# A change to a kernel

A Trainium2 kernel in raw Bass. Each change is traced through the code before it is run; then its result is given, and at the end why.

## The inputs

From the reference program:

~~~python
kernel_name = 'mk_prb_d4_jaxref_r8_4963f0'
~~~

The reference program's inputs, by name, type and shape:

~~~text
L0_attn_hidden_states: float32 [2, 2048, 128]
L0_attn_in_proj_w: float32 [128, 512]
L0_attn_conv_w: float32 [256, 4]
L0_attn_conv_b: float32 [256]
L0_attn_x_proj_w: float32 [256, 96]
L0_attn_dt_proj_w: float32 [64, 256]
L0_attn_dt_proj_b: float32 [256]
L0_attn_dt_ln_w: float32 [64]
L0_attn_b_ln_w: float32 [16]
L0_attn_c_ln_w: float32 [16]
L0_attn_A_log: float32 [256, 16]
L0_attn_D_skip: float32 [256]
L0_attn_out_proj_w: float32 [256, 128]
L0_attn_input_ln_w: float32 [128]
L0_attn_pre_moe_ln_w: float32 [128]
L0_attn_gate_w: float32 [128, 512]
L0_attn_up_w: float32 [128, 512]
L0_attn_down_w: float32 [512, 128]
L0_ffn_gate_w: float32 [32, 128]
L0_ffn_expert_gate: float32 [32, 64, 128]
L0_ffn_expert_up: float32 [32, 64, 128]
L0_ffn_expert_down: float32 [32, 128, 64]
L0_ffn_shared_gate_w: float32 [64, 128]
L0_ffn_shared_up_w: float32 [64, 128]
L0_ffn_shared_down_w: float32 [128, 64]
L1_attn_attention_mask: int32 [4, 512]
L1_attn_Wk: float32 [128, 128]
L1_attn_bk: float32 [128]
L1_attn_Wka: float32 [128, 128]
L1_attn_bka: float32 [128]
L1_attn_Wv: float32 [128, 128]
L1_attn_bv: float32 [128]
L1_attn_gamma: float32 [128]
L1_attn_beta: float32 [128]
L1_ffn_router_w: float32 [128, 4]
L1_ffn_router_b: float32 [4]
L1_ffn_load_balancer: float32 [4]
L1_ffn_sw_w1: float32 [128, 512]
L1_ffn_sw_w3: float32 [128, 512]
L1_ffn_sw_w2: float32 [512, 128]
L1_ffn_me_eq_w: float32 [128, 128]
L1_ffn_me_eq_b: float32 [128]
L1_ffn_me_wv: float32 [128, 128]
L1_ffn_me_bv: float32 [128]
L1_ffn_me_wo: float32 [128, 128]
L1_ffn_me_bo: float32 [128]
L1_ffn_me_c1w: float32 [128, 256]
L1_ffn_me_c1b: float32 [256]
L1_ffn_me_c2w: float32 [256, 128]
L1_ffn_me_c2b: float32 [128]
L1_ffn_ce_syn_w: float32 [128, 128]
L1_ffn_ce_syn_b: float32 [128]
L1_ffn_ce_wv: float32 [128, 128]
L1_ffn_ce_bv: float32 [128]
L1_ffn_ce_wo: float32 [128, 128]
L1_ffn_ce_bo: float32 [128]
L1_ffn_ce_n1g: float32 [128]
L1_ffn_ce_n1b: float32 [128]
L1_ffn_ce_f1w: float32 [128, 256]
L1_ffn_ce_f1b: float32 [256]
L1_ffn_ce_f2w: float32 [256, 128]
L1_ffn_ce_f2b: float32 [128]
L1_ffn_ce_n2g: float32 [128]
L1_ffn_ce_n2b: float32 [128]
L1_ffn_ce_gen_w: float32 [128, 128]
L1_ffn_ce_gen_b: float32 [128]
L1_ffn_ml_w1: float32 [128, 512]
L1_ffn_ml_b1: float32 [512]
L1_ffn_ml_w2: float32 [512, 128]
L1_ffn_ml_b2: float32 [128]
L2_attn_qkv_w: float32 [384, 128]
L2_attn_proj_w: float32 [128, 128]
L2_attn_proj_b: float32 [128]
L2_attn_curvature: float32 [1, 4, 1, 1]
L2_ffn_weight: float32 [128, 128]
L3_attn_Wq: float32 [128, 128]
L3_attn_bq: float32 [128]
L3_attn_Wk: float32 [128, 128]
L3_attn_bk: float32 [128]
L3_attn_Wv: float32 [128, 128]
L3_attn_bv: float32 [128]
L3_attn_Wo: float32 [128, 128]
L3_attn_bo: float32 [128]
L3_ffn_Wq: float32 [128, 512]
L3_ffn_Wkv: float32 [128, 1024]
L3_ffn_Ws: float32 [128, 8]
L3_ffn_Wo: float32 [8, 64, 128]
L3_ffn_bo: float32 [8, 128]
~~~

## The kernel

This version passes the check below. Parts that the changes do not touch are left out, as marked.

~~~python
from contextlib import ExitStack, contextmanager
import numpy as np
import concourse.bass as bass
from concourse import mybir
F32 = mybir.dt.float32
BF16 = mybir.dt.bfloat16
ALU = mybir.AluOpType
ACT = mybir.ActivationFunctionType
AX = mybir.AxisListType
B, S, D = 2, 2048, 128
T = B * S
CH = 512
NC = T // CH
CPB = S // CH
NT = T // 128
# ... lines 16 to 19 left out
        self.at, n = {}, 0
# ... lines 21 to 70 left out
    def sb(self, name, shape, dt=F32):
        return self.stack.enter_context(self.nc.sbuf_tensor(f"{self.name}_{name}", shape, dt))
    def ps(self, name, shape, dt=F32):
        return self.stack.enter_context(self.nc.psum_tensor(f"{self.name}_{name}", shape, dt))
# ... lines 75 to 77 left out
def wait(eng, sem, value, alone=None):
    eng.wait_ge(sem, value)
    if alone is not None:
        eng.sem_inc(alone, 1)
# ... lines 82 to 111 left out
        ps = sc.ps("ps", [128, NC * CH])
# ... lines 113 to 157 left out
        ps = sc.ps("ps", [128, NC * CH])
        ready, act_done, dve_done = sc.sem("ready"), sc.sem("act_done"), sc.sem("dve_done")
        counts = {"act": 0, "dve": 0}
        before = []
# ... lines 162 to 213 left out
def expert_blocks(nc, name, src, blocks, weights, dst, resid, bias=None):
    nb = len(blocks)
    m = [b["gate"].shape[1] for b in blocks]
    twice = [b.get("up") is not None and b.get("sel") is not None for b in blocks]
    with Scope(nc, name) as sc:
# ... lines 219 to 224 left out
        with nc.Block() as block:
            @block.tensor
            def _(pe):
# ... lines 228 to 233 left out
                with pe.Fori(0, NC) as c:
                    for j, blk in enumerate(blocks):
                        if j >= 2:
                            wait(pe, hid_done, c * nb + (j - 1), pe_waits if m[j] < 128 else None)
                        pe.matmul(g_ps[0:m[j], j % 2, :], blk["gate"], cols(src, c), start=True, stop=True).then_inc(gate_ready, 1)
                        if blk.get("up") is not None:
                            last = pe.matmul(u_ps[0:m[j], j % 2, :], blk["up"], cols(src, c), start=True, stop=True)
                        if blk.get("sel") is not None:
                            last = pe.matmul(w_ps[0:m[j], j % 2, :], blk["sel"], cols(weights, c), start=True, stop=True)
                        last.then_inc(factors_ready, 1)
# ... lines 244 to 247 left out
            def _(act):
                with act.Fori(0, NC) as c:
                    for j, blk in enumerate(blocks):
                        wait(act, gate_ready, c * nb + (j + 1))
                        if j >= 2:
                            wait(act, hid_done, c * nb + (j - 1))
# ... lines 254 to 256 left out
            def _(dve):
                dve.sem_inc(out_free, 1)
                steps = Steps(dve, own)
                with steps.loop(NC, sum(twice) + (bias is not None)) as c:
                    for j, blk in enumerate(blocks):
                        wait(dve, act_done, c * nb + (j + 1))
                        wait(dve, factors_ready, c * nb + (j + 1))
                        if j >= 2:
                            wait(dve, down_done, c * nb + (j - 1))
# ... lines 266 to 271 left out
                    wait(dve, down_done, c * nb + nb)
# ... lines 273 to 303 left out
def split3(nc, name, src, dst, rows, part):
    with Scope(nc, name) as sc:
        hi, r1, mid = sc.sb("hi", [rows, T], BF16), sc.sb("r1", [rows, T]), sc.sb("mid", [rows, T], BF16)
# ... lines 307 to 318 left out
def softplus(nc, pre, tmp):
    with Scope(nc, "softplus") as sc:
        own, ln_done, dve_done = sc.sem("act_step"), sc.sem("ln_done"), sc.sem("dve_done")
        with nc.Block() as block:
# ... lines 323 to 334 left out
            def _(dve):
                for h in range(2):
                    for b in range(B):
                        wait(dve, ln_done, h * B + b + 1)
                        p, t = pre[:, h, b * S:(b + 1) * S], tmp[:, b * S:(b + 1) * S]
                        dve.scalar_tensor_tensor(out=p, in0=p, scalar=0.0, in1=t, op0=ALU.max, op1=ALU.add).then_inc(dve_done, 1)
def selective_scan(nc, dt, xs, zs, bc, bc_sel, A, D_skip, ident):
    NSEG = S // SEG
    with Scope(nc, "scan") as sc:
# ... lines 344 to 357 left out
        with nc.Block() as block:
            @block.tensor
            def _(pe):
# ... lines 361 to 371 left out
                def add_up(g, n, first, last):
                    for k in range(2):
                        wait(pe, hc_ready, u(g, n, k) + 3)
                        if first:
                            wait(pe, y_taken, g * 2 + (k + 1))
                        for q in range(SEG // CH):
                            mm = pe.matmul(y_ps[:, k, q * CH:(q + 1) * CH], ident, hC[:, k, q * CH:(q + 1) * CH],
                                           start=first, stop=last)
                        mm.then_inc(hc_used, 1)
# ... lines 381 to 412 left out
            def _(dve):
                dve.sem_inc(b_used, 1)
                dve.sem_inc(c_copied, 1)
                for credit in (scanned, hc_ready, hc_used, y_taken):
                    dve.sem_inc(credit, 2)
# ... lines 418 to 506 left out
def router_logits(pe, ps, src, w, n, biases=None, ones=None):
    for t in range(NT):
        out = ps[:, t * n:(t + 1) * n]
        last = not biases
        mm = pe.matmul(out, src[:, t * 128:(t + 1) * 128], w, start=True, stop=last)
# ... lines 512 to 524 left out
def spread_weights(nc, name, w, e, wT, ident_b):
    with Scope(nc, name) as sc:
        parts = sc.sb("parts", [128, NT, 3 * e], BF16)
        rest = sc.sb("rest", [128, NT, e])
        ps = sc.ps("ps", [128, T], BF16)
        own, parts_done, turned, copied = sc.sem("dve_step"), sc.sem("parts_done"), sc.sem("turned"), sc.sem("copied")
        per = 8
        with nc.Block() as block:
            @block.vector
            def _(dve):
                steps = Steps(dve, own)
                hi, mid, low = (parts[:, :, q * e:(q + 1) * e] for q in range(3))
# ... lines 537 to 539 left out
                dve.tensor_tensor(low, rest[:, :, :], mid, ALU.subtract).then_inc(parts_done, 1)
# ... lines 541 to 551 left out
def route_groups(nc, src, router, tri, w):
    groups, kept, k = 8, 4, 8
    with Scope(nc, "route0") as sc:
# ... lines 555 to 558 left out
        ps = sc.ps("ps", [128, NT * NE0])
        own, logits_ready, scored = sc.sem("dve_step"), sc.sem("logits_ready"), sc.sem("scored")
        maxed = sc.sem("maxed")
        with nc.Block() as block:
# ... lines 563 to 570 left out
            def _(dve):
# ... lines 572 to 589 left out
                dve.tensor_tensor(w, w, total[:, :, :].to_broadcast([128, NT, NE0]), ALU.mult).then_inc(maxed, 1)
# ... lines 591 to 623 left out
def route_softmax(nc, src, router, biases, ones_row, tri, w):
    with Scope(nc, "route1") as sc:
# ... lines 626 to 628 left out
        ps = sc.ps("ps", [128, NT * NE1])
        own, logits_ready, shifted, exped = sc.sem("dve_step"), sc.sem("logits_ready"), sc.sem("shifted"), sc.sem("exped")
        with nc.Block() as block:
# ... lines 632 to 639 left out
            def _(dve):
# ... lines 641 to 645 left out
                dve.tensor_tensor(rank[:, :, :], logit[:, :, :], top[:, :, :].to_broadcast([128, NT, NE1]),
                                  ALU.subtract).then_inc(shifted, 1)
# ... lines 648 to 652 left out
def weighted_sum(nc, name, x, consts, product, wT):
    n = len(consts) + 1
    with Scope(nc, name) as sc:
# ... lines 656 to 660 left out
        with nc.Block() as block:
# ... lines 662 to 675 left out
            def _(dve):
                dve.sem_inc(done, 1)
# ... lines 678 to 698 left out
        ps = sc.ps("ps", [128, 8, CH])
# ... lines 700 to 746 left out
ST = S // 128
# ... lines 748 to 751 left out
        ps = sc.ps("ps", [128, NT * n])
# ... lines 753 to 766 left out
def head_inputs(nc, xn, W, cos, sin, jobs):
# ... lines 768 to 771 left out
    with Scope(nc, "hi") as sc:
# ... lines 773 to 775 left out
        rest, t_rest = sc.sb("rest", [128, 4, CH]), sc.sb("t_rest", [128, 4, CH])
# ... lines 777 to 786 left out
        with nc.Block() as block:
# ... lines 788 to 803 left out
            def _(act):
# ... lines 805 to 817 left out
                def highs(n):
                    act.wait_ge(scaled, n + 1)
                    act.activation(part(parts, n, 0), a[:, n % 4, :], ACT.Copy).then_inc(high, 1)
                    act.activation(part(t_parts, n, 0), time[:, n % 4, :], ACT.Copy).then_inc(t_high, 1)
                def mids(n):
                    act.wait_ge(rested, n + 1)
                    act.activation(part(parts, n, 1), rest[:, n % 4, :], ACT.Copy).then_inc(mid, 1)
# ... lines 825 to 829 left out
            def _(dve):
# ... lines 831 to 853 left out
                def rests(n):
                    dve.wait_ge(high, n + 1)
                    if n >= 4:
                        dve.wait_ge(low, n - 3)
                    dve.tensor_tensor(rest[:, n % 4, :], a[:, n % 4, :], part(parts, n, 0), ALU.subtract).then_inc(rested, 1)
                def lows(n):
                    dve.wait_ge(mid, n + 1)
                    dve.tensor_tensor(part(parts, n, 2), rest[:, n % 4, :], part(parts, n, 1), ALU.subtract).then_inc(low, 1)
# ... lines 862 to 864 left out
            def _(pool):
                def rests(n):
# ... lines 867 to 869 left out
                    pool.tensor_tensor(t_rest[:, n % 4, :], time[:, n % 4, :], part(t_parts, n, 0), ALU.subtract).then_inc(t_rested, 1)
                def lows(n):
                    pool.wait_ge(t_mid, n + 1)
                    pool.tensor_tensor(part(t_parts, n, 2), t_rest[:, n % 4, :], part(t_parts, n, 1), ALU.subtract).then_inc(t_low, 1)
# ... lines 874 to 886 left out
def store_rows(nc, name, m, n, dram, ident_b, negate):
    with Scope(nc, name) as sc:
        parts, rest = sc.sb("parts", [128, 3, n], BF16), sc.sb("rest", [128, n])
        turned_sb = sc.sb("turned", [128, 3, 2, 128], BF16)
        ps = sc.ps("ps", [128, 3, 2, 128], BF16)
        own, split, turned, copied, stored = (sc.sem(k) for k in ("dve_step", "split", "turned_", "copied", "stored"))
        pieces = [(o, min(128, n - o)) for o in range(0, n, 128)]
        with nc.Block() as block:
            @block.vector
            def _(dve):
# ... lines 897 to 902 left out
                dve.tensor_tensor(parts[:, 2, :], rest[:, :], parts[:, 1, :], ALU.subtract).then_inc(split, 1)
# ... lines 904 to 907 left out
            def _(pe):
                pe.wait_ge(split, 1)
# ... lines 910 to 922 left out
def load_stacks(sp, q_dst, k_dst, qd, kd, head, b, sem, rows=HD, at=0):
# ... lines 924 to 928 left out
def row_extremes(nc, name, loads, rows, heads, m, op, mask, ident_b):
    with Scope(nc, name) as sc:
        q, k = sc.sb("q", [64 + rows, 2, S], BF16), sc.sb("k", [64 + rows, 2, S], BF16)
        mt = sc.sb("mt", [128, 2, ST])
        ps = sc.ps("ps", [128, 2, S])
# ... lines 934 to 937 left out
        with nc.Block() as block:
# ... lines 939 to 947 left out
            def _(pe):
                pe.sem_inc(scored, 2 * ST)
# ... lines 950 to 965 left out
            def _(dve):
                dve.sem_inc(reduced, 2)
                with dve.Fori(0, B * pairs) as hp:
                    for p in range(2):
                        for i in range(ST):
                            dve.wait_ge(scored, (hp * 2 + p) * ST + (i + 1 + 2 * ST))
                            n = (i + 1) * 128
                            dve.tensor_reduce(mt[:, p, i:i + 1], ps[:, i % 2, 0:n], AX.X, op).then_inc(reduced, 1)
# ... lines 974 to 977 left out
def causal_pass(nc, name, loads, rows, pairs, head0, values, o_dram, z_dram, mask_b, ident_b, chain=None):
    nh = 2 * len(STEPS)
    SP_RING, P_RING = 3, 4
    with Scope(nc, name) as sc:
# ... lines 982 to 985 left out
        s_ps, o_ps = sc.ps("s_ps", [128, SP_RING, 2, CH]), sc.ps("o_ps", [128, CH])
# ... lines 987 to 989 left out
        alone, sp_waits = sc.sem("pool_waits"), sc.sem("sp_waits")
        n_dma = [0]
        ch = chain(sc, P, s_ps) if chain else None
        with nc.Block() as block:
            @block.sync
            def _(sp):
                with sp.Fori(0, pairs) as hp:
# ... lines 997 to 1003 left out
                    wait(sp, o_copied, hp * CPB + (CPB + 1), sp_waits)
# ... lines 1005 to 1009 left out
                    wait(sp, o_stored, (hp + 1) * 128, sp_waits)
# ... lines 1011 to 1020 left out
            def _(pe):
                pe.sem_inc(summed, nh)
# ... lines 1023 to 1059 left out
            def _(act):
# ... lines 1061 to 1063 left out
                act.sem_inc(exped, SP_RING)
                with act.Fori(0, pairs) as hp:
                    for n in range(nh):
# ... lines 1067 to 1069 left out
                        act.activation(P[:, n % P_RING, :, lo:CH], s_ps[:, n % SP_RING, :, lo:CH], ACT.Exp).then_inc(exped, 1)
            @block.vector
            def _(dve):
                dve.sem_inc(o_copied, 1)
# ... lines 1074 to 1131 left out
def hyperbolic(nc, C, W, qd, kd, qtd, ktd, m_hyp, values, o_dram, z_dram, io, ident_b, masks):
# ... lines 1133 to 1137 left out
    with Scope(nc, "hyp") as sc:
# ... lines 1139 to 1155 left out
        def chain(sc2, P, s_ps):
# ... lines 1157 to 1164 left out
            RING = 3
# ... lines 1166 to 1169 left out
            def pe_part(pe, hp, s_ps):
                for qc in range(CPB):
                    for half in range(2):
                        n = qc * 2 + half
                        if n == 0:
                            pe.wait_ge(freed, hp * (2 * len(STEPS)) + RING)
                        if n >= RING:
                            pe.wait_ge(m_done, hp * 8 + (n - RING + 1))
# ... lines 1178 to 1182 left out
            def dve_part(dve, hp, nh, scored, exped, collect):
                for n in range(8):
                    dve.wait_ge(spread, hp * 8 + (n + 1))
                    dve.tensor_copy(mb[:, n // 2, 2 * (n % 2):2 * (n % 2) + 2, :], s_ps[:, n % RING, :, :]).then_inc(m_done, 1)
                dve.wait_ge(m_done, hp * 8 + 8)
                def clip(n):
# ... lines 1189 to 1191 left out
                    dve.tensor_scalar(a[:, n % 4, :, lo:], s_ps[:, n % RING, :, lo:], least, None, ALU.max).then_inc(freed, 1)
                    dve.wait_ge(freed, hp * nh + (n + 1 + RING))
# ... lines 1194 to 1205 left out
                def shift(n):
# ... lines 1207 to 1209 left out
                    dve.tensor_tensor(u[:, n % 4, :, lo:], u[:, n % 4, :, lo:], mb[:, qc, 2 * half:2 * half + 2, lo:],
                                      ALU.subtract).then_inc(shifted, 1)
                def hide(n):
# ... lines 1213 to 1217 left out
                    else:
                        dve.sem_inc(exped, 1)
# ... lines 1220 to 1235 left out
            def act_part(act, pairs, nh, scored, exped, summed):
                act.sem_inc(exped, RING)
                act.sem_inc(freed, RING)
                act.sem_inc(exp_raw, 4)
# ... lines 1240 to 1269 left out
                        for f, at in ((root, n + 2), (exps, n), (cosh, n + 2), (score, n + 2)):
                            if at < nh:
                                f(hp, at)
                                f(hp, at + 1)
            return dict(load=load_m, pe=pe_part, dve=dve_part, act=act_part, freed=freed)
# ... lines 1275 to 1281 stand in the diff
    N_LOOP = (NHD - FIRST) // LOOP
    with Scope(nc, "cs") as sc:
        q, k = sc.sb("q", [128, 2, S], BF16), sc.sb("k", [128, 2, S], BF16)
        E = sc.sb("E", [128, E_RING, 2, HALF])
        neg, z = sc.sb("neg", [128, 2, G, 2]), sc.sb("z", [128, 2, G, 2])
# ... lines 1287 to 1293 stand in the diff
        summed, r_copied, own, cleared = sc.sem("summed"), sc.sem("r_copied"), sc.sem("dve_step"), sc.sem("cleared")
        sp_waits, alone = sc.sem("sp_waits"), sc.sem("dve_waits")
        n_dma = 4 * NP
        class Segment:
            def __init__(self, it, n_heads):
                self.n, self.it = n_heads, it
                self.head0 = 0 if it is None else FIRST
            def count(self, per_head, n):
                at = self.head0 * per_head + n
                return at if self.it is None else self.it * (LOOP * per_head) + at
# ... lines 1304 to 1307 left out
        def segments(eng, emit):
            emit(Segment(None, FIRST))
            with eng.Fori(0, N_LOOP) as it:
                emit(Segment(it, LOOP))
        with nc.Block() as block:
            @block.sync
            def _(sp):
                def get(it, p):
                    head = it * 2 + p
                    for base in (0, 64):
                        for slot in range(NP):
                            at = slice(base + slot * HD, base + (slot + 1) * HD)
                            for dst, src, stack in ((q, qd, Q_STACK), (k, kd, K_STACK)):
# ... lines 1321 to 1327 stand in the diff
                get(0, 0)
                get(0, 1)
                with sp.Fori(0, NHD // 2 - 1) as it:
                    for p in range(2):
                        wait(sp, scored, (it * 2 + (p + 1)) * (2 * ST), sp_waits)
                        get(it + 1, p)
                        put(it, p)
                for p in range(2):
                    put(NHD // 2 - 1, p)
                for p in range(2):
                    sp.wait_ge(r_stored[p], 16 * (NHD // 2) + 16)
            @block.tensor
            def _(pe):
                def score(seg, t, h):
                    p, i, u = (t // ST) % 2, t % ST, 2 * t + h
                    if i == 0 and h == 0:
                        pe.wait_ge(loaded[p], seg.count(8 * n_dma, (t // ST // 2 + 1) * 16 * n_dma))
                    pe.wait_ge(exped, seg.count(2 * ST, u + 1))
                    for c in range(2):
                        half = slice(64 * c, 64 * c + 64)
                        at = slice((2 * h + c) * CH, (2 * h + c + 1) * CH)
                        mm = pe.matmul(s_ps[:, seg.slot(u, RING, 2), c * CH:(c + 1) * CH], k[half, p, i * 128:(i + 1) * 128],
                                       q[half, p, at], start=True, stop=True)
                    mm.then_inc(scored, 1)
# ... lines 1352 to 1362 stand in the diff
                def emit(seg):
# ... lines 1364 to 1376 stand in the diff
                def emit(seg):
                    for t in seg.tiles():
                        j, g = t % G, (t // G) % 2
                        if seg.it is not None or t >= E_RING:
                            act.wait_ge(summed, seg.count(ST, t - E_RING + 1))
                        for h in range(2):
                            u = 2 * t + h
                            act.wait_ge(maxed, seg.count(2 * ST, u + 1))
                            act.activation(E[:, seg.slot(t, E_RING), h, :], s_ps[:, seg.slot(u, RING, 2), :], ACT.Exp,
                                           bias=neg[:, g, j, h:h + 1], accum_out=z[:, g, j, h:h + 1]).then_inc(exped, 1)
                        if j == G - 1:
                            act.wait_ge(gap_ready, seg.count(ST // G, t // G + 1))
                            act.activation(gap[:, :, :], gap[:, :, :], ACT.Exp).then_inc(gap_exped, 1)
                segments(act, emit)
            @block.vector
            def _(dve):
# ... lines 1393 to 1399 stand in the diff
                PER_GROUP = 4
                def gaps(seg, t):
                    g = (t // G) % 2
                    steps(dve.tensor_reduce(low[:, :, 0], neg[:, g, :, :], AX.X, ALU.min))
                    if seg.it is not None or t >= G:
                        dve.wait_ge(w_ready, seg.count(ST // G, t // G))
                    dve.tensor_tensor(gap[:, :, :], low[:, :, :].to_broadcast([128, G, 2]), neg[:, g, :, :],
                                      ALU.subtract).then_inc(gap_ready, 1)
                def weights(seg, t):
                    g = (t // G) % 2
                    dve.wait_ge(gap_exped, seg.count(ST // G, t // G + 1))
                    steps(dve.tensor_tensor(z[:, g, :, :], z[:, g, :, :], gap[:, :, :], ALU.mult))
                    steps(dve.tensor_reduce(total[:, :, 0], z[:, g, :, :], AX.X, ALU.add))
                    steps(dve.reciprocal(total[:, :, :], total[:, :, :]))
                    if seg.it is not None or t >= 2 * G:
                        dve.wait_ge(summed, seg.count(ST, t // G * G - G))
                    dve.tensor_tensor(w[:, g, :, :], gap[:, :, :], total[:, :, :].to_broadcast([128, G, 2]),
                                      ALU.mult).then_inc(w_ready, 1)
                def collect(seg, e):
# ... lines 1419 to 1425 stand in the diff
                        for t in seg.tiles():
                            for h in range(2):
                                u, j, g = 2 * t + h, t % G, (t // G) % 2
                                dve.wait_ge(scored, seg.count(2 * ST, u + 1))
                                dve.tensor_reduce(neg[:, g, j, h:h + 1], s_ps[:, seg.slot(u, RING, 2), :], AX.X, ALU.max,
                                                  negate=True).then_inc(maxed, 1)
                                if j == G - 1 and h == 1:
                                    wait(dve, maxed, seg.count(2 * ST, u + 1), alone)
# ... lines 1434 to 1440 stand in the diff
                        assert steps.k == PER_GROUP * groups - 3, steps.k
                    else:
                        steps.base, steps.k = seg.it * (PER_GROUP * groups) + (PER_GROUP * FIRST * ST // G - 3), 0
                        done()
                        assert steps.k == PER_GROUP * groups, steps.k
                segments(dve, emit)
                steps.base, steps.k = PER_GROUP * (NHD * ST // G) - 3, 0
                last = Segment(N_LOOP - 1, LOOP)
                weights(last, LOOP * ST - 1)
                collect(last, LOOP - 1)
def embed_attention(nc, x, xn, C, W, io):
    with Scope(nc, "l3a") as sc:
# ... lines 1453 to 1466 left out
        load(nc, "load_r", [(r[c * HD:(c + 1) * HD, :].rearrange("x (e t) -> x e t", t=128),
                             spread[c].unsqueeze(0).to_broadcast([HD, NT, 128])) for c in range(16)])
# ... lines 1469 to 1474 left out
        ps = sc.ps("ps", [128, NT * NH3])
# ... lines 1476 to 1490 left out
def start_output(nc, x, s, bo, ident, acc):
    with Scope(nc, "start") as sc:
        sT = sc.sb("sT", [NH3, 2, 4, 128])
        s_ps, a_ps = sc.ps("s_ps", [128, 2, CH]), sc.ps("a_ps", [128, 2, 4, 128])
        turned, turned_sb, added, copied = sc.sem("turned"), sc.sem("turned_sb"), sc.sem("added"), sc.sem("copied")
        with nc.Block() as block:
            @block.tensor
            def _(pe):
                for q in range(NT // 4):
                    if q >= 2:
                        pe.wait_ge(turned_sb, q - 1)
                    for t in range(4):
                        mm = pe.transpose(s_ps[0:NH3, q % 2, t * 128:(t + 1) * 128], s[:, 4 * q + t, :], ident)
# ... lines 1504 to 1513 left out
            def _(dve):
                for q in range(NT // 4):
# ... lines 1516 to 1518 left out
                    dve.tensor_copy(sT[:, q % 2, :, :].rearrange("p t n -> p (t n)"), s_ps[0:NH3, q % 2, :]).then_inc(turned_sb, 1)
                    dve.wait_ge(added, q + 1)
                    dve.tensor_copy(acc[:, 4 * q:4 * q + 4, :], a_ps[:, q % 2, :, :]).then_inc(copied, 1)
def dense_attention(nc, qd, kd, vd, s, wo2, ident, acc):
    QUADS, UNITS, AHEAD = 2 * CPB, 8, 11
    N = QUADS * UNITS
    with Scope(nc, "da") as sc:
        q, k = sc.sb("q", [128, 2, S]), sc.sb("k", [128, 2, S])
        v = sc.sb("v", [128, 2, ST, DH3])
        P = sc.sb("P", [128, 4, 2, CH])
        mx, neg = sc.sb("mx", [128, 4, 2]), sc.sb("neg", [128, 4])
        high, mid, rest = sc.sb("high", [128, 4], BF16), sc.sb("mid", [128, 4], BF16), sc.sb("rest", [128, 4])
        nb = sc.sb("nb", [128, 4, 2, 64])
        rows, ones_b = sc.sb("rows", [128, 2, CH], BF16), sc.sb("ones_b", [128, 128], BF16)
        ones_f = sc.sb("ones_f", [128, 2])
        psum, zs = sc.sb("psum", [128, 2, CH]), sc.sb("zs", [128, 2, CH])
        rz, w = sc.sb("rz", [128, 4]), sc.sb("w", [128, 2, 4])
        o_sb = sc.sb("o_sb", [128, 2, CH])
        m_ps, s_ps = sc.ps("m_ps", [128, 2, CH]), sc.ps("s_ps", [128, 2, 2, CH])
        o_ps, x_ps = sc.ps("o_ps", [128, CH]), sc.ps("x_ps", [128, CH])
        loaded, cleared = [sc.sem("loaded0"), sc.sem("loaded1")], sc.sem("cleared")
        max_scored, max_reduced = sc.sem("max_scored"), sc.sem("max_reduced")
        neg_ready, turned, rowed = sc.sem("neg_ready"), sc.sem("turned"), sc.sem("rowed")
# ... lines 1542 to 1544 left out
        own, alone, sp_waits, pool_waits = sc.sem("dve_step"), sc.sem("dve_waits"), sc.sem("sp_waits"), sc.sem("pool_waits")
# ... lines 1546 to 1553 left out
        def before(it, quad):
            return (it, quad - 1) if quad else (it - 1, QUADS - 1)
        with nc.Block() as block:
            @block.sync
            def _(sp):
# ... lines 1559 to 1567 left out
                with sp.Fori(0, NH3 - 1) as it:
                    for p in range(2):
                        wait(sp, weighed, it * N + (p + 1) * (N // 2), sp_waits)
                        get(it + 1, p)
            @block.tensor
            def _(pe):
                def maxima(it, g):
                    p, quad, i, h = g // (N // 2), g // UNITS, g % UNITS // 2, g % 2
# ... lines 1576 to 1580 left out
                    for c in range(2):
                        mm = pe.matmul(m_ps[:, c, :], q[half(c), p, tile * 128:(tile + 1) * 128],
                                       k[half(c), p, (2 * h + c) * CH:(2 * h + c + 1) * CH], start=True, stop=True)
                    mm.then_inc(max_scored, 1)
                def score(it, g):
                    p, quad, u = g // (N // 2), g // UNITS, g % UNITS
                    if not (isinstance(it, int) and it * N + g < 2):
                        pe.wait_ge(exped, it * N + (g - 1))
                    if u == 0:
                        pe.wait_ge(rowed, it * QUADS + (quad + 1))
                    for c in range(2):
                        kt = 2 * u + c
                        pe.matmul(s_ps[:, g % 2, c, :], k[half(c), p, kt * 128:(kt + 1) * 128],
                                  q[half(c), p, (quad % CPB) * CH:(quad % CPB + 1) * CH], start=True, stop=False)
                    for c in range(2):
                        mm = pe.matmul(s_ps[:, g % 2, c, :], ones_b[half(c), :], rows[half(c), quad % 2, :], start=False, stop=True)
                    mm.then_inc(scored, 1)
                def weigh(it, g):
                    p, quad, u = g // (N // 2), g // UNITS, g % UNITS
                    pe.wait_ge(exped, it * N + (g + 1))
                    if u == 0 and not (isinstance(it, int) and it * QUADS + quad == 0):
                        pe.wait_ge(o_copied, it * QUADS + quad)
                    for c in range(2):
                        mm = pe.matmul(o_ps[half(c), :], v[:, p, 2 * u + c, :], P[:, g % 4, c, :], start=(u == 0), stop=(u == UNITS - 1))
                    mm.then_inc(weighed, 1)
                def turn(it, quad):
                    pe.wait_ge(neg_ready, it * QUADS + (quad + 1))
                    if not (isinstance(it, int) and it * QUADS + quad < 2):
                        pe.wait_ge(y_added, it * QUADS + (quad - 1))
                    for t in range(4):
                        mm = pe.transpose(x_ps[:, t * 128:(t + 1) * 128], nb[:, t, :, :].rearrange("p c n -> p (c n)"), ident)
                    mm.then_inc(turned, 1)
                def z_sums(it, quad):
                    pe.wait_ge(zs_ready, it * QUADS + (quad + 1))
# ... lines 1615 to 1617 left out
                def project(it, quad):
                    pe.wait_ge(z_read, it * QUADS + (quad + 1))
                    pe.wait_ge(o_copied, it * QUADS + (quad + 1))
# ... lines 1621 to 1624 left out
                def emit(it, first, last):
                    if first:
                        pe.wait_ge(cleared, 3)
                        for g in range(UNITS):
                            maxima(it, g)
                        turn(it, 0)
                        score(it, 0)
                        for g in range(UNITS, AHEAD):
                            maxima(it, g)
# ... lines 1634 to 1640 stand in the diff
                        elif not last:
                            maxima(it + 1, g + AHEAD - N)
                        if g + 1 < N:
                            score(it, g + 1)
                        elif not last:
# ... lines 1646 to 1651 left out
                    if last:
                        pe.wait_ge(y_added, it * QUADS + (QUADS - 1))
                        z_sums(it, QUADS - 1)
                        project(it, QUADS - 1)
                heads(pe, emit)
            @block.scalar
            def _(act):
                def exp(it, g):
# ... lines 1660 to 1663 left out
                    act.activation(P[:, g % 4, :, :], s_ps[:, g % 2, :, :], ACT.Exp).then_inc(exped, 1)
                def copy_rows(it, quad):
                    act.wait_ge(turned, it * QUADS + (quad + 1))
                    act.activation(rows[:, quad % 2, :], x_ps[:, :], ACT.Copy).then_inc(rowed, 1)
                def copy_o(it, quad):
                    act.wait_ge(weighed, it * N + (quad + 1) * UNITS)
                    if not (isinstance(it, int) and it * QUADS + quad < 2):
                        act.wait_ge(y_ready, it * QUADS + (quad - 1))
                    act.activation(o_sb[:, quad % 2, :], o_ps[:, :], ACT.Copy).then_inc(o_copied, 1)
                def emit(it, first, last):
                    if first:
                        copy_rows(it, 0)
                    for g in range(N):
                        quad, u = g // UNITS, g % UNITS
# ... lines 1678 to 1684 stand in the diff
                heads(act, emit)
            @block.gpsimd
            def _(pool):
                def emit(it, first, last):
                    for g in range(N):
                        quad, u = g // UNITS, g % UNITS
# ... lines 1691 to 1693 left out
                        if u == 1:
                            if not (first and quad == 0):
                                wait(pool, zs_ready, it * QUADS + quad, pool_waits)
# ... lines 1697 to 1700 left out
                        if u == UNITS - 1:
                            if not (first and quad < 2):
                                pool.wait_ge(z_ready, it * QUADS + (quad - 1))
# ... lines 1704 to 1707 left out
            def _(dve):
                dve.memset(nb[:, :, :, :], 0.0).then_inc(cleared, 1)
                dve.memset(ones_b[:, :], 1.0).then_inc(cleared, 1)
                dve.memset(ones_f[:, :], 1.0).then_inc(cleared, 1)
                dve.wait_ge(cleared, 3)
                steps = Steps(dve, own)
                PER_QUAD = 7
                def maxima(it, g):
                    dve.wait_ge(max_scored, it * N + (g + 1))
                    dve.tensor_reduce(mx[:, g % UNITS // 2, g % 2:g % 2 + 1], m_ps[:, :, :].rearrange("p c n -> p (c n)"), AX.X, ALU.max,
                                      negate=True).then_inc(max_reduced, 1)
                def split(it, quad):
                    wait(dve, max_reduced, it * N + (quad + 1) * UNITS, alone)
                    steps(dve.tensor_reduce(neg[:, :], mx[:, :, :], AX.X, ALU.min))
# ... lines 1722 to 1733 stand in the diff
                    wait(dve, z_read, it * QUADS + (quad + 1), alone)
                    p, first_tile = quad // CPB, (quad // CPB) * ST + (quad % CPB) * 4
                    steps(dve.tensor_tensor(w[:, quad % 2, :].unsqueeze(2), rz[:, :].unsqueeze(2),
                                            s[:, first_tile:first_tile + 4, bass.ds(it, 1)], ALU.mult))
                def add(it, quad):
                    dve.wait_ge(y_ready, it * QUADS + (quad + 1))
# ... lines 1740 to 1745 left out
                def emit(it, first, last):
                    if first:
                        for g in range(AHEAD):
                            maxima(it, g)
                            if g % UNITS == UNITS - 1:
                                split(it, 0)
                    for g in range(N):
                        quad, u = g // UNITS, g % UNITS
# ... lines 1754 to 1766 stand in the diff
                def counted(it, first, last):
                    per = PER_QUAD * QUADS
                    steps.base, steps.k = (0, 0) if first else (it * per + (PER_QUAD - 1 - 1), 0)
                    emit(it, first, last)
                heads(dve, counted)
def project_parts(nc, name, xn, jobs):
    n_stores = 16 * len(jobs[0][3])
    with Scope(nc, name) as sc:
        parts = sc.sb("parts", [128, 2, 3, T], BF16)
        rest = sc.sb("rest", [128, 4, CH])
        ps = sc.ps("ps", [128, 4, CH])
        made, high, rested, mid, low = (sc.sem(n) for n in ("made", "high", "rested", "mid", "low"))
        stored = [sc.sem("stored0"), sc.sem("stored1")]
        steps = [(j, c) for j in range(len(jobs)) for c in range(NC)]
        with nc.Block() as block:
# ... lines 1782 to 1788 left out
            def _(act):
                def middle(n):
                    j, c = steps[n]
                    act.wait_ge(rested, n + 1)
                    act.activation(parts[:, j % 2, 1, c * CH:(c + 1) * CH], rest[:, n % 4, :], ACT.Copy).then_inc(mid, 1)
                for n, (j, c) in enumerate(steps):
# ... lines 1795 to 1797 left out
                    act.activation(parts[:, j % 2, 0, c * CH:(c + 1) * CH], ps[:, n % 4, :],
                                   ACT.Copy if jobs[j][2] is None else ACT.Identity, scale=jobs[j][1],
                                   **({} if jobs[j][2] is None else dict(bias=jobs[j][2]))).then_inc(high, 1)
# ... lines 1801 to 1804 left out
            def _(dve):
                def last(n):
                    j, c = steps[n]
                    dve.wait_ge(mid, n + 1)
                    at = slice(c * CH, (c + 1) * CH)
                    dve.tensor_tensor(parts[:, j % 2, 2, at], rest[:, n % 4, :], parts[:, j % 2, 1, at], ALU.subtract).then_inc(low, 1)
                for n, (j, c) in enumerate(steps):
                    dve.wait_ge(high, n + 1)
# ... lines 1813 to 1815 left out
                    dve.scalar_tensor_tensor(out=rest[:, n % 4, :], in0=ps[:, n % 4, :], scalar=scale if bias is None else bias,
                                             in1=parts[:, j % 2, 0, c * CH:(c + 1) * CH],
                                             op0=ALU.mult if bias is None else ALU.add, op1=ALU.subtract).then_inc(rested, 1)
                    if n >= 2:
                        last(n - 2)
# ... lines 1821 to 1833 left out
def project_values(nc, xn, w, vd):
    G = 8
    with Scope(nc, "pv") as sc:
        V = sc.sb("V", [128, 2, NH3, G, DH3])
        ps = sc.ps("ps", [128, 4, CH])
        made, copied, stored = sc.sem("made"), sc.sem("copied"), [sc.sem("stored0"), sc.sem("stored1")]
        with nc.Block() as block:
# ... lines 1841 to 1856 left out
            def _(sp):
                for g in range(NT // G):
                    sp.wait_ge(copied, G * (g + 1))
                    for h in range(NH3):
                        sp.dma_start(vd[h, :, g * G:(g + 1) * G, :], V[:, g % 2, h, :, :]).then_inc(stored[g % 2], 16)
                for p in range(2):
                    sp.wait_ge(stored[p], 16 * NH3 * (NT // G // 2))
def project_rows(nc, name, xn, jobs):
    steps = [(j, c) for j in range(len(jobs)) for c in range(NC)]
    with Scope(nc, name) as sc:
        out = sc.sb("out", [128, 2, T])
        ps = sc.ps("ps", [128, 4, CH])
# ... lines 1869 to 2069 left out
~~~

## The check

Each version is built for the chip and then run in the instruction-level simulator with its race detector on. The run must end, and the outputs must be finite and agree with the reference within bounds. A version can fail by a data race, a semaphore race, a deadlock, NaN or inf, wrong values, a read of memory that it has not written, or a refusal by the build. The simulator fills memory that was never written with NaN and refuses most reads of bytes that still belong to an earlier tile. The race detector takes semaphore waits and drains, with what follows from them, as order. Queue order serves between TensorE's matmuls and transposes, except in the row-tile case below; on another engine it does not order a compute instruction's write after an earlier compute instruction's read, whatever the distance. It also counts as data races, when nothing orders them, two engines on one PSUM bank and 32-partition quadrant, reads included; two matmuls from different row tiles of one tiling mode into one bank and quadrant; and two Pool instructions in which different Q7 cores both read or both write the same 16 partitions, the cores being counted from each operand's start partition. A wait on an engine's compute instruction covers its earlier compute instructions. Most reads of SBUF or PSUM bytes last written under another tensor's name are refused, padding included.

## Change 1, to the kernel above

~~~diff
--- before.py
+++ after.py
@@ -1275,7 +1275,7 @@
         causal_pass(nc, "hypb", loads, rows, N_HYP // 2, N_DOT, values, o_dram, z_dram, masks["big_kq"], ident_b, chain)
 NH3, DH3, TOP3 = 8, 64, 3
 def column_softmax_sums(nc, qd, kd, r_dram):
-    NHD, G, RING, E_RING = B * 16, 8, 3, 12
+    NHD, G, RING, E_RING, LAG = B * 16, 8, 3, 12, 10
     HALF = S // 2
     rows = NP * HD
     FIRST, LOOP = 2, 6
@@ -1287,7 +1287,7 @@
         low, gap = sc.sb("low", [128, G, 1]), sc.sb("gap", [128, G, 2])
         total, w = sc.sb("total", [128, G, 1]), sc.sb("w", [128, 2, G, 2])
         r_sb = sc.sb("r_sb", [128, 2, CH])
-        s_ps, r_ps = sc.ps("s_ps", [128, RING, HALF]), sc.ps("r_ps", [128, CH])
+        s_ps, r_ps = sc.ps("s_ps", [128, RING, HALF]), sc.ps("r_ps", [128, 2, CH])
         loaded, r_stored = [sc.sem("loaded0"), sc.sem("loaded1")], [sc.sem("r_stored0"), sc.sem("r_stored1")]
         scored, maxed, exped = sc.sem("scored"), sc.sem("maxed"), sc.sem("exped")
         gap_ready, gap_exped, w_ready = sc.sem("gap_ready"), sc.sem("gap_exped"), sc.sem("w_ready")
@@ -1321,7 +1321,7 @@
                                 sp.dma_start(dst[at, p, :], src[stack[slot], :, bass.ds(head, 1), :].rearrange("x e n -> x (e n)"))\
                                   .then_inc(loaded[p], 16)
                 def put(it, p):
-                    wait(sp, r_copied, it * 2 + (p + 2), sp_waits)
+                    wait(sp, r_copied, it * 2 + (p + 1), sp_waits)
                     sp.dma_start(r_dram[bass.ds(it * 2 + p, 1), :].rearrange("e (j n) -> (e j) n", j=4), r_sb[0:128:32, p, :])\
                       .then_inc(r_stored[p], 16)
                 sp.wait_ge(cleared, 2)
@@ -1352,11 +1352,11 @@
                 def add_up(seg, t):
                     i, g = t % ST, (t // G) % 2
                     pe.wait_ge(w_ready, seg.count(ST // G, t // G + 1))
-                    if i == 0:
-                        pe.wait_ge(r_copied, seg.count(1, t // ST + 1))
+                    if i == 0 and (seg.it is not None or t // ST >= 2):
+                        pe.wait_ge(r_copied, seg.count(1, t // ST - 1))
                     for a in range(4):
                         weight = w[:, g, t % G, a // 2:a // 2 + 1].to_broadcast([128, 32])
-                        mm = pe.matmul(r_ps[32 * a:32 * a + 32, :], weight,
+                        mm = pe.matmul(r_ps[32 * a:32 * a + 32, t // ST % 2, :], weight,
                                        E[:, seg.slot(t, E_RING), a // 2, (a % 2) * CH:(a % 2 + 1) * CH],
                                        start=(i == 0), stop=(i == ST - 1))
                     mm.then_inc(summed, 1)
@@ -1364,13 +1364,11 @@
                     for t in seg.tiles():
                         score(seg, t, 0)
                         score(seg, t, 1)
-                        j = t % G
-                        if 3 <= j < 7 and (seg.it is not None or t >= G):
-                            for a in range(2):
-                                add_up(seg, t - j - G + 2 * (j - 3) + a)
+                        if seg.it is not None or t >= LAG:
+                            add_up(seg, t - LAG)
                 segments(pe, emit)
                 last = Segment(N_LOOP - 1, LOOP)
-                for t in range(LOOP * ST - G, LOOP * ST):
+                for t in range(LOOP * ST - LAG, LOOP * ST):
                     add_up(last, t)
             @block.scalar
             def _(act):
@@ -1393,7 +1391,6 @@
                 dve.memset(q[:, :, :], 0.0).then_inc(cleared, 1)
                 dve.memset(k[:, :, :], 0.0).then_inc(cleared, 1)
                 dve.sem_inc(exped, RING)
-                dve.sem_inc(r_copied, 1)
                 for p in range(2):
                     dve.sem_inc(r_stored[p], 16)
                 steps = Steps(dve, own)
@@ -1419,7 +1416,7 @@
                     p = e % 2
                     dve.wait_ge(summed, seg.count(ST, (e + 1) * ST))
                     dve.wait_ge(r_stored[p], seg.count(8, (e // 2 + 1) * 16))
-                    dve.tensor_copy(r_sb[:, p, :], r_ps[:, :]).then_inc(r_copied, 1)
+                    dve.tensor_copy(r_sb[:, p, :], r_ps[:, p, :]).then_inc(r_copied, 1)
                 def emit(seg):
                     groups = seg.n * (ST // G)
                     def done():
@@ -1434,7 +1431,7 @@
                                     gaps(seg, t)
                                 if j == 1 and h == 0 and (seg.it is not None or t >= G):
                                     weights(seg, t - G)
-                                if t % ST == G - 1 and h == 0 and (seg.it is not None or t >= ST):
+                                if t % ST == LAG + 2 and h == 0 and (seg.it is not None or t >= ST):
                                     collect(seg, t // ST - 1)
                     if seg.it is None:
                         done()
@@ -1634,7 +1631,7 @@
                     for g in range(N):
                         quad, u = g // UNITS, g % UNITS
                         lag = not (first and quad == 0)
-                        if u == 6 and not (last and quad == QUADS - 1):
+                        if u == 7 and not (last and quad == QUADS - 1):
                             turn(*((it, quad + 1) if quad + 1 < QUADS else (it + 1, 0)))
                         if g + AHEAD < N:
                             maxima(it, g + AHEAD)
@@ -1678,7 +1675,7 @@
                         exp(it, g)
                         if u == 0 and not (first and quad == 0):
                             copy_o(*before(it, quad))
-                        if u == 6 and not (last and quad == QUADS - 1):
+                        if u == 7 and not (last and quad == QUADS - 1):
                             copy_rows(*((it, quad + 1) if quad + 1 < QUADS else (it + 1, 0)))
                     if last:
                         copy_o(it, QUADS - 1)
@@ -1722,12 +1719,15 @@
                     steps(dve.tensor_copy(high[:, :], neg[:, :]))
                     if not (isinstance(it, int) and it * QUADS + quad == 0):
                         dve.wait_ge(turned, it * QUADS + quad)
-                    steps(dve.tensor_copy(nb[:, :, :, 0], high[:, :].unsqueeze(2).to_broadcast([128, 4, 2])))
+                    twice = [128, 4, 2]
                     steps(dve.tensor_tensor(rest[:, :], neg[:, :], high[:, :], ALU.subtract))
+                    steps(dve.tensor_tensor(nb[:, :, :, 0], neg[:, :].unsqueeze(2).to_broadcast(twice), rest[:, :].unsqueeze(2).to_broadcast(twice),
+                                            ALU.subtract))
                     steps(dve.tensor_copy(mid[:, :], rest[:, :]))
-                    steps(dve.tensor_copy(nb[:, :, :, 1], mid[:, :].unsqueeze(2).to_broadcast([128, 4, 2])))
-                    dve.tensor_tensor(nb[:, :, :, 2], rest[:, :].unsqueeze(2).to_broadcast([128, 4, 2]),
-                                      mid[:, :].unsqueeze(2).to_broadcast([128, 4, 2]), ALU.subtract).then_inc(neg_ready, 1)
+                    steps(dve.tensor_tensor(nb[:, :, :, 2], rest[:, :].unsqueeze(2).to_broadcast(twice), mid[:, :].unsqueeze(2).to_broadcast(twice),
+                                            ALU.subtract))
+                    dve.tensor_tensor(nb[:, :, :, 1], rest[:, :].unsqueeze(2).to_broadcast(twice), nb[:, :, :, 2],
+                                      ALU.subtract).then_inc(neg_ready, 1)
                 def weights(it, quad):
                     dve.wait_ge(z_ready, it * QUADS + (quad + 1))
                     dve.reciprocal(rz[:, :], x_ps[:, 0:8:2]).then_inc(z_read, 1)
@@ -1754,13 +1754,13 @@
                         at, m = (it, g + AHEAD) if g + AHEAD < N else (it + 1, g + AHEAD - N)
                         if not last or g + AHEAD < N:
                             maxima(at, m)
-                            if m % UNITS == UNITS - 1:
-                                split(at, m // UNITS)
                         if not (first and quad == 0):
                             if u == 3:
                                 weights(*before(it, quad))
                             if u == 5:
                                 add(*before(it, quad))
+                        if u == 5 and not (last and quad == QUADS - 1):
+                            split(*((it, quad + 1) if quad + 1 < QUADS else (it + 1, 0)))
                     if last:
                         weights(it, QUADS - 1)
                         add(it, QUADS - 1)
~~~

### Trace

1. Hunks in order.
 - h1 adds `LAG = 10`.
 - h2 widens `r_ps` to two banks.
 - h3 lowers the `put` wait on `r_copied` by 1.
 - h4 makes `add_up` choose the bank by head parity and wait for `r_copied` of the head two back.
 - h5 issues one `add_up` per tile, ten tiles late.
 - h6 drops the `r_copied` credit.
 - h7 copies from the parity bank.
 - h8 moves `collect` to `t % ST == 12`.
 - h9 and h10 move `turn` and `copy_rows` from u 6 to u 7.
 - h11 rebuilds the three parts in `nb`.
 - h12 moves `split` on the vector queue to u == 5, after `add`.

2. PSUM size. `s_ps` is 3 × 1024 × 4 = 12288 bytes and `r_ps` is 2 × 512 × 4 = 4096, together 16384, the whole 16 KiB of a partition. Does another PSUM tensor live beside them? Printed scopes such as `ps [128, NC * CH]` also take all eight banks and open inside their own functions. The caller's lines are partly left out, and no printed line shows an outer PSUM tensor open at the call. Each half of `r_ps` is one bank, so a matmul output stays inside one bank.

3. `add_up` indices. In the first segment, t = 10..31 gives tiles 0..21. In the loop, rel -10..85 are emitted, and the tail gives 86..95. Rel -10 on the first trip is tile 22: i = -10 % 16 = 6, g = (-2) % 2 = 0, bank (-1) % 2 = 1, and `w_ready` count 4 - 1 = 3. Tile 22 directly has i 6, group 2, head 1 and needs 3, so these agree. LOOP is six heads, so parity holds across trips. The body of `slot` is left out.

4. `r_copied`. Head e with i = 0 now waits for e - 1 copies, meaning head e - 2 is copied; heads 0 and 1 skip the wait. Rel head 0 on trip 0 waits for 2 - 1 = 1, which is head 0's copy. `put(it, p)` waits for 2·it + p + 1, exactly that head's copy. With the credit gone, both printed waiters were lowered to match.

5. Does the lag form a cycle? PE issues `add_up(8gr)` at t = 8gr + 10; `weights` for gr runs on the vector queue at t = 8gr + 9, h = 0, which needs only scores already issued. The scalar engine at tile t waits for `summed` t - 11, so `add_up(t - 12)`, issued at PE tile t - 2. `collect(e)` at tile 16(e+1) + 12 needs `add_up(16e + 15)`, issued at 16(e+1) + 9. SP reaches `put(it, 1)` with head 2·it + 2 already fetched by `get(it + 1, 0)`. No cycle appears.

6. Reuse of E, w and z. The slot of E for tile t is rewritten after `add_up(t - 12)`, matching the ring of 12. `w[:, g]` of group gr is rewritten after `summed` 8gr - 8, the end of group gr - 2. z of group gr starts after `add_up(8gr - 12)`, whose `w_ready` follows `weights` of gr - 2. The DVE copy of one bank waits on all sixteen sums of its head, while PE's next head uses the other bank. The Trainium skill says two engines collide by bank and quadrant, so the parity index keeps them apart.

7. Steps count in `split`. New awaited steps are the neg reduce, high, rest, nb 0, mid and nb 2, which make six; with the `w` product that is `PER_QUAD = 7`. The first head issues 6 + 8·6 + 7 = 61, equal to 56 + 5, the next base. `nb` 0 = neg - rest gives back high, and `nb` 1 = rest - `nb` 2 gives back mid; the sum of the three parts is kept. All operands are SBUF.

8. `turn` at u 7. At g = 7 it waits for `neg_ready` 2, from `split` on the vector queue at g = 5. PE has issued maxima 16 at g = 5 and 17 at g = 6, so the vector queue can get there. `score(8)` waits for `rowed` 2, which the scalar engine gives after `exp(7)`, whose score was issued at g = 6. No deadlock here.

9. `split` at u 5: which maxima precede it? `AHEAD` is 11 and `UNITS` is 8. At g = 4, `maxima(at, 15)` writes the last entry of quad 1; the old code split right there, since 15 % 8 = 7. The new code goes on to g = 5 and calls `maxima(0, 16)` before the split in the same trip. That reduce writes `mx[:, g % UNITS // 2, g % 2:g % 2 + 1]` with g = 16, which is `mx[:, 0, 0]`. `mx` is `[128, 4, 2]`, with no second buffer. Those bytes hold quad 1's first maximum, not yet consumed.

10. Is that write ordered with the split's read? On the first head with quad 0, the branch `if not (first and quad == 0)` is skipped, so `split(0, 1)` comes next. It does `wait(dve, max_reduced, it * N + (quad + 1) * UNITS, alone)`, with value 0 + 2·8 = 16. Increment 16 comes from `maxima(0, 15)`; `maxima(0, 16)` gives increment 17. The wait therefore passes with the seventeenth reduce outstanding, and `steps(dve.tensor_reduce(neg[:, :], mx[:, :, :], AX.X, ALU.min))` reads all of `mx`. The Trainium skill states that the Vector engine's drain between instructions does not make a same-engine read after write safe without a semaphore. `sem_inc(alone, 1)` is no wait on the reduce. Nothing printed orders the write to `mx[:, 0, 0]` before the read.

11. Middle and last trips. At g = 13, m = 24 again lands on entry 0 while the split for quad 2 waits for 24 and increment 25 is outstanding. Where g + 11 passes N = 64, as at g = 53, m = 64 becomes next-head unit 0, entry 0 again, before `split(it, 7)`. On these trips `add` stands between, with some lines left out; the first trip has no such line, so the fault does not depend on them.

12. Effect on values. Quad 1 takes its shift for rows of tile 0 from its second half of keys and from quad 2's first half. The same shift enters P and the sums, so softmax mostly cancels it unless scores lie far apart; wrong values or overflow are possible, not certain. The unordered write and read stand on every schedule.

13. Weighing. The column part closes on its counts and parity banks. The certain fault is the seventeenth maximum written to `mx[:, 0, 0]` against the split's read after a wait for 16. The forecast is a data race on SBUF in `dense_attention`, ahead of any value error.

Verdict before the run: it fails with a data race (chance of passing: 4 in 100).

### Result

The version failed with a data race.

~~~text
RaceCondition: Single-core race (core 0)
READ(da_mx) without proper synchronization with prior op WRITE(da_mx) which is DVE instruction #4418, but this READ is only synchronized with DVE instructions through #4417.
Prior Instruction I-24760 : DVE TensorReduce wait:S[da_max_scored]>=17 out=[dt.float32@da_mx_set:[[8, 128], [1, 1]]] in=[dt.float32@da_m_ps_set:[[1024, 128], [1, 1024]]] op=AluOpType.max axis=AxisListType.X negate=True  update:S[da_max_reduced]++1
Current Instruction I-24763 : DVE TensorReduce out=[dt.float32@da_neg_set:[[4, 128], [1, 4]]] in=[dt.float32@da_mx_set:[[8, 128], [2, 4], [1, 2]]] op=AluOpType.min axis=AxisListType.X  update:S[da_dve_step]++1
~~~

## Trying a fix

Steps 9 and 10 found this fault: the message's `DVE` write I-24760, waiting for `da_max_scored` 17, is `maxima(0, 16)`, instruction #4418. The read I-24763 is `split(0, 1)`, synchronized only through #4417. A second `mx` buffer keeps the later split.

~~~diff
--- before.py
+++ after.py
@@ -1524,5 +1524,5 @@
         v = sc.sb("v", [128, 2, ST, DH3])
         P = sc.sb("P", [128, 4, 2, CH])
-        mx, neg = sc.sb("mx", [128, 4, 2]), sc.sb("neg", [128, 4])
+        mx, neg = sc.sb("mx", [128, 2, 4, 2]), sc.sb("neg", [128, 4])
         high, mid, rest = sc.sb("high", [128, 4], BF16), sc.sb("mid", [128, 4], BF16), sc.sb("rest", [128, 4])
         nb = sc.sb("nb", [128, 4, 2, 64])
@@ -1712,9 +1712,9 @@
                 def maxima(it, g):
                     dve.wait_ge(max_scored, it * N + (g + 1))
-                    dve.tensor_reduce(mx[:, g % UNITS // 2, g % 2:g % 2 + 1], m_ps[:, :, :].rearrange("p c n -> p (c n)"), AX.X, ALU.max,
+                    dve.tensor_reduce(mx[:, g // UNITS % 2, g % UNITS // 2, g % 2:g % 2 + 1], m_ps[:, :, :].rearrange("p c n -> p (c n)"), AX.X, ALU.max,
                                       negate=True).then_inc(max_reduced, 1)
                 def split(it, quad):
                     wait(dve, max_reduced, it * N + (quad + 1) * UNITS, alone)
-                    steps(dve.tensor_reduce(neg[:, :], mx[:, :, :], AX.X, ALU.min))
+                    steps(dve.tensor_reduce(neg[:, :], mx[:, quad % 2, :, :], AX.X, ALU.min))
                     steps(dve.tensor_copy(high[:, :], neg[:, :]))
                     if not (isinstance(it, int) and it * QUADS + quad == 0):
~~~

Maximum 16 now lands in half 0 while `split(0, 1)` reads half 1, complete at count 16. Maximum 24 reuses half 1 only after the split's awaited reduce. `QUADS` is even, so parity holds across heads. Step counts stay the same. The cost is 32 more bytes per partition of SBUF, likely available. Increment 17 is likely ordered after 16 through PE's reuse of `m_ps`. A hidden fault around the later `turn` remains the main risk. Chance of passing: 87 in 100.

The patched version passed the check.

The run confirms that with two `mx` slots the split may stay at `u == 5`, after `add`, and no hidden fault showed in the simulator; the patched version was not run on a chip. The patch cures the fault: it adds no wait, and gives up 32 bytes of SBUF per partition. That increment 17 follows 16 through the reuse of `m_ps` is a guess at left-out tensor-queue lines. No run tested a single hunk alone.

## Why change 1 failed

The deciding rule is a skill page's: the Vector engine's drain does not make a same-engine read after write safe. The hazard is therefore real on a chip.

Before the change, `split` ran in the trip of `m % UNITS == UNITS - 1`. The last maximum issued before it was the eighth of its own quad, which its wait counted.

Whether outputs would suffer is not run: `mx` feeds only the softmax shift.

The trace in hindsight. Steps 9 and 10 decided it, and both hold. Step 5 goes too far in saying that `weights` needs only scores: it also waits for `gap_exped` and, from group 2 on, for `summed` 8gr - 8, but that sum is issued at PE tile 8gr + 1, so its finding of no cycle stands. Step 3 left the body of `slot` open, step 2 the outer PSUM tensors, and step 11 part of `add`; the verdict rested on none of them. The patched version keeps the column part and the new `split` position, and its pass settles the doubts of steps 2 to 8 for the simulator only. The value risk in step 12, quad 2's maximum replacing one of quad 1's, comes from the same overwrite, and the patched version does not have it.

To carry over. When a consumer is moved later in a loop whose producer runs ahead, list which producer calls now precede it, check whether one reuses the single buffer, and compare the consumer's wait value with that call's increment. Raising the wait to count that call would order the two, but the consumer would then read the overwritten value; the buffer needs a second slot, or the consumer must come before that call.
